# A change to a kernel

A Trainium2 kernel in raw Bass. Each change is traced through the code before it is run; then its result is given, and at the end why.

## The inputs

From the reference program:

~~~python
kernel_name = 'mk_seq_preln_d2_jaxref_r8_53b847'
~~~

The reference program's inputs, by name, type and shape:

~~~text
L0_attn_x: float32 [4, 1024, 128]
L0_attn_W_kv: float32 [128, 32]
L0_attn_g_kv: float32 [32]
L0_attn_W_kdec: float32 [32, 128]
L0_attn_W_vdec: float32 [32, 128]
L0_attn_W_q: float32 [128, 64]
L0_attn_W_qdec: float32 [64, 128]
L0_attn_W_krope: float32 [128, 512]
L0_attn_W_qrope: float32 [64, 512]
L0_attn_W_o: float32 [128, 128]
L0_ffn_router_w: float32 [128, 8]
L0_ffn_router_b: float32 [8]
L0_ffn_w1: float32 [8, 128, 1024]
L0_ffn_w2: float32 [8, 512, 128]
L1_attn_Wqkv: float32 [384, 128]
L1_attn_bqkv: float32 [384]
L1_attn_Wout: float32 [128, 128]
L1_attn_bout: float32 [128]
L1_attn_Wgate: float32 [128, 128]
L1_attn_bgate: float32 [128]
L1_attn_pos_bias: float32 [38, 16]
L1_ffn_ln_gamma: float32 [128]
L1_ffn_ln_beta: float32 [128]
L1_ffn_abel_w: float32 [128, 128]
L1_ffn_abel_b: float32 [128]
L1_ffn_moe_gate_w: float32 [128, 8]
L1_ffn_moe_gate_b: float32 [8]
L1_ffn_ew1: float32 [8, 128, 256]
L1_ffn_eb1: float32 [8, 256]
L1_ffn_ew2: float32 [8, 256, 128]
L1_ffn_eb2: float32 [8, 128]
L1_ffn_gens: float32 [3, 128, 128]
L1_ffn_gc_w: float32 [256, 1]
L1_ffn_gc_b: float32 [1]
~~~

## The kernel

This version passes the check below. Parts that the changes do not touch are left out, as marked.

~~~python
import numpy as np
import concourse.bass as bass
from concourse import mybir
from collections import namedtuple
from contextlib import ExitStack
F32 = mybir.dt.float32
F32R = mybir.dt.float32r
BF16 = mybir.dt.bfloat16
U32 = mybir.dt.uint32
ALU = mybir.AluOpType
ACT = mybir.ActivationFunctionType
AX = mybir.AxisListType
B, T, D = 4, 1024, 128
NT = B * T // 128
OFFS = sorted(set(range(33)) | {48, 64, 96, 128, 192})
NEG = -1.0e30
SCALE0 = float(1.0 / np.sqrt(np.float32(40.0)))
# ... lines 18 to 21 left out
FULL0 = -(-((B - 1) * T - 8 * 127) // 128)
# ... lines 23 to 25 left out
    def wait_ge(self, sem, n):
        n += sem.base
        if n > self.met.get(sem.h.name, 0):
            self.met[sem.h.name] = n
            self.eng.wait_ge(sem.h, n)
# ... lines 31 to 35 left out
Work = namedtuple("Work", "kind n at slot before")
class Order:
    def __init__(self, slots):
        self.slots, self.log, self.count, self.items = slots, {r: [] for r in slots}, {}, []
    def add(self, kind, *at, ring=None):
        n = self.count[kind] = self.count.get(kind, 0) + 1
        slot = before = None
        if ring:
            log, size = self.log[ring], self.slots[ring]
            slot, before = len(log) % size, log[-size] if len(log) >= size else None
            log.append((kind, n))
        w = Work(kind, n, at, slot, before)
        self.items.append(w)
        return w
def run_beside(main, side, late, ratio):
    k = -float(late)
    alive = True
    for _ in main:
# ... lines 54 to 60 left out
    for _ in side:
        pass
def all_of(*parts):
    for part in parts:
        for _ in part:
            pass
class Program:
    def __init__(self, nc, ctx, a, out):
        self.nc, self.ctx, self.a, self.out = nc, ctx, a, out
        self.sems = {}
# ... lines 71 to 78 stand in the diff
        self.low = self.sb(ctx, "low", [128, 2048])
        self.mid = self.sb(ctx, "mid", [128, 2048])
        self.ident = self.sb(ctx, "ident", [128, 128])
        self.stats = self.sb(ctx, "stats", [128, 8, 6])
        self.mv = self.sb(ctx, "mv", [128, 8, 2])
        self.rs = self.sb(ctx, "rs", [128, 8])
        self.half = self.sb(ctx, "half", [128, 8])
        self.barriers = 0
    def sem(self, name):
        if name not in self.sems:
            self.sems[name] = Signal(self.ctx.enter_context(self.nc.semaphore(name)), 0)
        return self.sems[name]
    def again(self, name, old, value):
        self.sems[name] = Signal(self.sem(old).h, self.sem(old).base + value)
    def follow(self, kind, old):
        n = self.order.count[old] * (2 if old in BY_HALF else 1)
        self.again("pe_" + kind, "pe_" + old, n)
        self.again("rd_" + kind, "rd_" + old, n)
    def made(self, kind):
        return self.sem("pe_" + kind)
    def done(self, kind):
        return self.sem("rd_" + kind)
    def sb(self, st, name, shape, dt=F32):
# ... lines 102 to 122 left out
def ln_apply(p, ve, dst, src, some):
    for i in some:
        ins = ve.tensor_scalar(dst[:, i, :], src[:, i, :], p.mv[:, i, 0:1], p.rs[:, i:i + 1], ALU.subtract, ALU.mult)
    return ins
BY_HALF = ("st", "rope")
def free_half(p, lane, w, h):
    if w.before:
        kind, n = w.before
# ... lines 131 to 138 left out
CAP, RW0 = B * T + 128, 132
class Route0:
    loads = ("rw", "iota", "rb", "tri", "one", "base", "first", "idn")
    def __init__(self, p, st):
# ... lines 143 to 147 left out
        self.lg, self.m8, self.d8, self.ex, self.oh, self.pa = (sb(n, [128, 4, 8]) for n in ("lg0", "m80", "d80", "ex0", "oh0", "pa0"))
        self.hot = sb("hot0", [128, 32], BF16)
        self.tri, self.one = sb("tri16", [128, 128], BF16), sb("one16", [128, 128], BF16)
        self.i8, self.fi, self.sm, self.posf = sb("i80", [128, 4, 8], U32), sb("fi0", [128, 4]), sb("sm0", [128, 4]), sb("posf0", [128, 4])
        self.posu, self.share = [sb(f"posu0{q}", [128, 4], U32) for q in range(3)], sb("share", [128, 32])
        self.xr, self.xT = [], []
        self.n, self.slot = {}, {}
    def more_room(self, p, st):
        for q in (1, 2):
            self.xr.append(p.sb(st, f"xr{q}", [128, 4, RW0]))
            self.xT.append(p.sb(st, f"xrT{q}", [128, 512]))
    def pieces(self, o, b, h):
        o.add("ln1", b, h)
        yield
        self.n[b, h] = o.add("ln2", b, h).n
# ... lines 163 to 175 stand in the diff
            o.add("send0", b, h, i)
            yield
def room0(w):
    return max(0, 2 * (w.at[0] - B + 1) + w.at[1] + 1) if w.at[0] == B - 1 else 0
def route0_tensor(p, r, pe, te, w):
    s, S, m, q = w.slot, p.S, r.small, room0(w)
    if w.kind == "rT":
        pe.wait_ge(p.sem("v_xr"), w.n)
        turn_over(te, p, S[s], r.xr[q][:, :, 0:128], 4).then_inc(p.made("rT").h, 1)
    elif w.kind == "rl":
        pe.wait_ge(p.sem("d_r0"), 16 * len(r.loads))
        pe.wait_ge(p.done("rT"), w.n)
        for i in range(4):
            ins = te.matmul(S[s][:, 8 * i:8 * i + 8], r.xT[q][:, 128 * i:128 * i + 128], m["rw"][:], start=True, stop=True)
        ins.then_inc(p.made("rl").h, 1)
    elif w.kind == "rk":
# ... lines 192 to 197 left out
        ins.then_inc(p.made("rk").h, 1)
def route0_scalar(p, r, act, se, w):
    if w.kind == "rT":
        act.wait_ge(p.made("rT"), w.n)
        if not room0(w):
            act.wait_ge(p.made("wo"), 2 * (w.at[0] + 1))
            if w.n > 1:
                act.wait_ge(p.made("rl"), w.n - 1)
        se.activation(r.xT[room0(w)][:], p.S[w.slot][:, 0:512], ACT.Copy).then_inc(p.done("rT").h, 1)
    elif w.kind == "rhot":
        act.wait_ge(p.sem("v_negmax"), w.n)
        se.activation(r.ex[:], r.d8[:], ACT.Exp).then_inc(p.sem("a_ex").h, 1)
def route0_vector(p, r, dve, ve, w):
    S, s, m, q = p.S, w.slot, r.small, room0(w)
    n = 8 * w.at[0] + 4 * w.at[1]
    if w.kind == "rn":
# ... lines 214 to 216 left out
        if not q:
            dve.wait_ge(p.sem("v_spin"), min(8 * B, 4 * (2 * w.at[0] + w.at[1] + 4)))
# ... lines 219 to 222 left out
    elif w.kind == "rl":
        dve.wait_ge(p.made("rl"), w.n)
        ve.tensor_tensor(r.lg[:], S[s][:, 0:32].rearrange("p (n e) -> p n e", e=8),
                         m["rb"][:, None, :].broadcast_to([128, 4, 8]), ALU.add).then_inc(p.done("rl").h, 1)
        dve.wait_ge(p.done("rl"), w.n)
# ... lines 228 to 239 left out
            ve.tensor_copy(r.one[:], m["one"][:])
        ve.tensor_copy(r.hot[:], r.oh[:].rearrange("p n e -> p (n e)")).then_inc(p.sem("v_hot").h, 1)
    elif w.kind == "rpos":
        s = r.slot["rk", w.at[0], w.at[1]]
        dve.wait_ge(p.made("rk"), w.n)
        dve.then(ve.tensor_tensor(r.pa[:], S[s][:, 0:32].rearrange("p (n e) -> p n e", e=8), m["base"][:, None, :].broadcast_to([128, 4, 8]), ALU.add))
        ve.tensor_tensor(m["base"][:], m["base"][:], S[s][:, 64:72], ALU.add).then_inc(p.done("rk").h, 1)
        dve.then(ve.tensor_tensor(r.pa[:], r.pa[:], r.oh[:], ALU.mult))
        dve.then(ve.tensor_reduce(r.posf[:], r.pa[:], AX.X, ALU.add))
        ve.tensor_copy(r.posu[q][:], r.posf[:]).then_inc(p.sem("v_pos0").h, 1)
        dve.wait_ge(p.sem("a_ex"), w.n)
        dve.then(ve.tensor_reduce(r.sm[:], r.ex[:], AX.X, ALU.add))
        dve.then(ve.reciprocal(r.share[:, n:n + 4], r.sm[:]))
def route0_gpsimd(p, r, pool, ge, w):
    if w.kind == "send0":
        q, i = room0(w), w.at[2]
        half = 2 * w.at[0] + w.at[1]
# ... lines 257 to 263 stand in the diff
NEXT = {(3, 0): ("ln1",), (3, 2): ("ln2",), (3, 5): ("ln3",), (3, 6): ("ln4",), (3, 8): ("xnT",), (3, 10): ("kv",),
        (4, 0): ("kv2",), (4, 3): ("kv3",), (4, 4): ("kvT",), (4, 6): ("v",), (4, 10): ("cq",), (5, 2): ("ck",)}
TURNS = {}
for n, (name, i) in enumerate((("cq", 0), ("cq", 1), ("ck", 0), ("ck", 1))):
    for later, kind in enumerate(("rope", "spin", "high", "low")):
        at = 8 + 4 * n + later
        TURNS.setdefault((at // 12, at % 12), []).append((kind, name, i))
ROUTES = [((2, 3), (2, 4), (2, 6), (2, 8), (2, 10), (3, 0), (3, 2), (3, 4), (3, 5), (3, 6), (3, 7)),
          ((6, 4), (6, 5), (6, 7), (6, 9), (6, 11), (7, 1), (7, 3), (7, 4), (7, 5), (7, 6), (7, 7))]
class Attn0:
    names = ("wkd", "wvd", "wo0")
    def __init__(self, p, st, route):
        self.route = route
# ... lines 277 to 283 left out
        self.R = {n: sb("rope_" + n, [128, 512]) for n in ("cq", "ck")}
        self.cos, self.sin = within(p.low, 0, T), within(p.low, T, T)
        self.mqk, self.mask, self.eye = sb("mqk", [128, 128]), sb("mask", [128, 128], BF16), sb("eye", [128, 128], BF16)
        self.xnT = within(p.mid, 0, T)
        self.kvs, self.kvT = sb("kvs", [128, 8, 32]), within(p.mid, T, T)
        self.CH = {n: within(p.big, 2 * T * i, 2, T, dt=F32R) for i, n in enumerate(("cq", "ck"))}
        self.RH = {n: within(p.big, 4 * T + 4 * T * i, 2, 2, T, dt=F32R) for i, n in enumerate(("cq", "ck"))}
        self.Q = [sb(f"Qp{i}", [128, 2, T], F32R) for i in range(4)]
        self.K = [sb(f"Kp{i}", [128, 2, T], F32R) for i in range(4)]
        self.V = [sb(f"V{i}", [128, 8, 16, 9]) for i in range(2)]
        self.P = [sb(f"P{i}", [128, 2, 512]) for i in range(NP0)]
        self.mx, self.mT = sb("mx", [128, 2, 8]), sb("mT", [16, 128], F32R)
        self.oT, self.rec = sb("oT", [128, 512]), sb("rec", [128, 8, 2])
        self.at, self.aT = sb("at", [128, 8, 128]), sb("aT", [128, 512])
        route.xr.append(self.tB[:].rearrange("p h d -> p (h d)")[:, 0:4 * RW0].rearrange("p (n w) -> p n w", w=RW0))
        route.xT.append(self.aT)
        self.ln = {}
        self.items = self.order(p.order)
    def order(self, o):
        start = len(o.items)
        pend, tails = [], []
# ... lines 305 to 334 stand in the diff
                        tails.pop(0)
                    yield
        def beside(u, step):
            b, n = u // 8 + 1, u // 4 + 1
            for h in range(2):
                if u >= 8 and (u % 8, step) in ROUTES[h]:
# ... lines 341 to 356 stand in the diff
              ("low", "ck", 1), "v")
        for i in range(12 + EARLY):
            maxima(i // 12, i % 12)
        for u in range(NU):
            for step, _ in enumerate(attend(u)):
                i = 12 * (u + 1) + step + EARLY
                if i // 12 <= NU:
                    maxima(i // 12, i % 12)
# ... lines 365 to 367 left out
        while pend:
# ... lines 369 to 374 left out
def blocks(w, pair):
    first = w.at[3] // 128
    some = [n for n in ((0, 3), (1, 2))[pair] if n >= first]
    return some, 2 - len(some)
def diagonal(w):
    u, qh, kb = w.at[:3]
    return 8 * u + kb + 1 if kb >= 4 * qh else 0
def rope_room(k, w):
    return (k.P[4], k.P[5]) if w.n in (2, 4) else (k.tA, k.tB)
def ship(k, u, name, high, dst, h):
    r, q = 16 * (2 * u % 8 + h), 8 * (2 * u % 16 + h)
    rope, content = k.RH[name][r:r + 16].bitcast(F32), k.CH[name][q:q + 8].bitcast(F32)
    for at, many, src in ((64, 2, rope[:, high]), (96, 1, content[:, high:high + 1]), (104, 2, content),
                          (0, 4, rope.rearrange("p a b t -> p (a b) t"))):
        yield dst[at:at + many * src.shape[0], h, :].bitcast(F32), src
def attn0_sync(p, k, f0, sp, ye):
# ... lines 391 to 394 left out
    for t, n in ((k.cos[:], "cos"), (k.sin[:], "sin"), (k.R["ck"][:], "wkr"), (k.mqk[:], "mqk")):
        ye.dma_start(t, a[n]).then_inc(p.sem("d_c").h, 16)
    for b in range(1, B):
# ... lines 398 to 400 left out
    for u in range(NU):
# ... lines 402 to 404 left out
        for name, tiles, high in (("cq", k.Q, 0), ("ck", k.K, 1)):
            dst = tiles[u % 4]
            if group:
                sp.wait_ge(p.sem("g_rope_l"), 4 * group - (2 if name == "cq" else 0))
            else:
                sp.wait_ge(p.sem("v_rope_l"), 2 if name == "cq" else 4)
            sp.wait_ge(p.done(name), b + 1)
            for h in range(1 if u == 1 or (u == 0 and name == "ck") else 2):
                for rows, src in ship(k, u, name, high, dst, h):
                    ye.dma_start(rows, src).then_inc(p.sem(f"d_{name[1]}{u % 4}").h, 16)
    for u in range(NU - 4, NU):
        shipped(p, sp, u, "cq", "ck")
# ... lines 417 to 430 left out
def attn0_tensor(p, k, pe, te):
    S, A, W = p.S, p.A, k.W
    for w in k.items:
        s = w.slot
        if w.kind not in BY_HALF:
            free_slot(p, pe, w)
        if w.kind in ("rT", "rl", "rk"):
            route0_tensor(p, k.route, pe, te, w)
        if w.kind == "xnT":
            pe.wait_ge(p.sem("d_id"), 16)
            pe.wait_ge(p.sem("v_xn"), w.n)
            turn_over(te, p, S[s], k.xn, 8).then_inc(p.made("xnT").h, 1)
        elif w.kind == "fuse":
            pe.wait_ge(p.sem("d_wf"), 16 * 3)
            te.matmul(S[s][:, 0:512], k.wqT[:], k.P[0][0:64, 0, :], start=True, stop=True)
            te.matmul(S[s][:, 512:640], k.wqT[:], k.P[2][0:64, 0, 0:128], start=True, stop=True).then_inc(p.made("fuse").h, 1)
        elif w.kind == "kv":
            pe.wait_ge(p.done("xnT"), w.n)
            pe.wait_ge(p.sem("d_w"), WEIGHTS0)
            for i in range(8):
                ins = te.matmul(S[s][:, 32 * i:32 * i + 32], k.xnT[:, 128 * i:128 * i + 128], k.wkv[:], start=True, stop=True)
            ins.then_inc(p.made("kv").h, 1)
        elif w.kind == "kvT":
            pe.wait_ge(p.sem("v_kvn"), w.n)
            turn_over(te, p, S[s][0:32, :], k.kvs, 8).then_inc(p.made("kvT").h, 1)
        elif w.kind in ("cq", "ck"):
            if w.kind == "cq":
                pe.wait_ge(p.done("xnT"), w.n)
                pe.wait_ge(p.done("fuse"), 1)
            else:
                pe.wait_ge(p.done("kvT"), w.n)
                pe.wait_ge(p.sem("v_weights"), 1)
            weight, src = (k.wqd, k.xnT) if w.kind == "cq" else (W["wkd"], k.kvT)
# ... lines 464 to 467 left out
        elif w.kind == "v":
            pe.wait_ge(p.done("kvT"), w.n)
            pe.wait_ge(p.sem("v_weights"), 1)
            for i in range(8):
                c = slice(128 * i, 128 * i + 128)
                ins = te.matmul(S[s][:, c], k.kvT[:, c], W["wvd"][:], start=True, stop=True)
            ins.then_inc(p.made("v").h, 1)
        elif w.kind == "rope":
            b, g, name, i = w.at
            c = slice(512 * i, 512 * i + 512)
            pe.wait_ge(p.done("xnT"), b + 1)
            pe.wait_ge(p.done("fuse"), 1)
            pe.wait_ge(p.sem("d_c"), CONSTS0)
            for e in range(2):
                m = 256 * g + 128 * e
                free_half(p, pe, w, e)
                te.matmul(S[s][:, 512 * e:512 * e + 512], k.R[name][:, m:m + 128], k.xnT[:, c], start=True, stop=True).then_inc(p.made("rope").h, 1)
        elif w.kind == "mx":
            u, qt, head = w.at
            Q, K, n = k.Q[u % 4], k.K[u % 4], 128 * (qt + 1)
            pe.wait_ge(p.sem("g_ones"), 1)
            pe.wait_ge(p.sem("v_weights"), 1)
            shipped(p, pe, u, "cq", "ck")
            for half in range(2):
# ... lines 492 to 494 left out
                te.matmul(S[s][:, 512 * half:512 * half + many], Q[0:120, h, 128 * qt:128 * qt + 128],
                          K[0:120, h, lo:lo + many], start=True, stop=not last)
                if last:
                    at = 512 * half + many
                    ins = te.matmul(S[s][:, at - 128:at], k.eye[:], k.mask[:], start=False, stop=True)
            ins.then_inc(p.made("mx").h, 1)
        elif w.kind == "mxT":
            pe.wait_ge(p.done("mx"), 12 * w.n)
            te.transpose(S[s][0:16, 0:128], k.mx[:].rearrange("p h n -> p (h n)"), p.ident[:]).then_inc(p.made("mxT").h, 1)
        elif w.kind == "st":
            u, qh, kb, c = w.at
            Q, K = k.Q[u % 4], k.K[u % 4]
# ... lines 507 to 524 stand in the diff
                    for h in range(2 if reached else 0):
                        o, c = 64 * pair + 32 * h, 256 * qh + 128 * skipped
                        moving = k.P[(e.n - 1) % NP0][:, h, :].rearrange("p (n q) -> p n q", q=128)[:, reached[0]:reached[-1] + 1:max(1, reached[-1] - reached[0]), :]
                        ins = te.matmul(A[u % 2][o:o + 9, c:256 * qh + 256], k.V[u // 8 % 2][:, kb, 2 * (u % 8) + h, :],
                                        moving, start=kb == 0, stop=kb == 4 * qh + (3 if pair == 0 else 2), tile_position=(0, o))
            ins.then_inc(p.made("pv").h, 1)
        elif w.kind == "oT":
            pe.wait_ge(p.done("ao"), w.n)
            for i in range(4):
                ins = te.transpose(S[s][:, 128 * i:128 * i + 128], k.oT[:, 128 * i:128 * i + 128], p.ident[:])
            ins.then_inc(p.made("oT").h, 1)
        elif w.kind == "aT":
            b, half = w.at
            pe.wait_ge(p.done("oT"), 8 * (b + 1))
            for i, n in enumerate((0, 1, 3, 2)):
                ins = te.transpose(S[s][:, 128 * i:128 * i + 128], k.at[:, 4 * half + n, :], p.ident[:])
            ins.then_inc(p.made("aT").h, 1)
        elif w.kind == "wo":
            pe.wait_ge(p.done("aT"), w.n)
            pe.wait_ge(p.sem("d_w"), WEIGHTS0)
            for i in range(4):
                c = slice(128 * i, 128 * i + 128)
                ins = te.matmul(S[s][:, c], k.aT[:, c], W["wo0"][:], start=True, stop=True)
            ins.then_inc(p.made("wo").h, 1)
def attn0_scalar(p, k, act, se):
    S, a = p.S, p.a
    se.dma_start(p.ident[:], a["ident"]).then_inc(p.sem("d_id").h, 16)
    for t, n in ((k.wqT[:], "wqT"), (k.P[0][0:64, 0, :], "wqr"), (k.P[2][0:64, 0, 0:128], "wqd")):
# ... lines 553 to 555 left out
    for w in k.items:
        s = w.slot
        if w.kind in ("rT", "rhot"):
            route0_scalar(p, k.route, act, se, w)
        if w.kind == "xnT":
            act.wait_ge(p.made("xnT"), w.n)
            if w.n > 1:
                act.wait_ge(p.made("rope"), 16 * (w.n - 1))
            se.activation(k.xnT, S[s][:], ACT.Copy).then_inc(p.done("xnT").h, 1)
        elif w.kind == "fuse":
            act.wait_ge(p.made("fuse"), 1)
            se.activation(k.R["cq"][:], S[s][:, 0:512], ACT.Copy)
            se.activation(k.wqd[:], S[s][:, 512:640], ACT.Copy).then_inc(p.done("fuse").h, 1)
        elif w.kind == "high":
# ... lines 570 to 574 left out
            se.activation(k.RH[name][:, 0 if name == "cq" else 1, :, 512 * i:512 * i + 512], rope_room(k, w)[0][:], ACT.Copy).then_inc(p.sem("a_rope").h, 1)
        elif w.kind == "kv":
            act.wait_ge(p.made("kv"), w.n)
            if w.n > 1:
                act.wait_ge(p.made("kvT"), w.n - 1)
            kv = S[s][:, 0:256].rearrange("p (n d) -> p n d", d=32)
            se.activation(k.kvs[:], kv, ACT.Copy).then_inc(p.done("kv").h, 1)
        elif w.kind == "kvT":
            act.wait_ge(p.made("kvT"), w.n)
            act.wait_ge(p.sem("g_kvT0"), 1)
            if w.n > 1:
                act.wait_ge(p.made("ck"), w.n - 1)
            se.activation(k.kvT[0:32, :], S[s][0:32, :], ACT.Copy).then_inc(p.done("kvT").h, 1)
        elif w.kind in ("cq", "ck"):
            act.wait_ge(p.made(w.kind), w.n)
            if w.n > 1:
                for u in range(8 * w.n - 12, 8 * w.n - 8):
                    shipped(p, act, u, w.kind)
            se.activation(k.CH[w.kind][:, 0 if w.kind == "cq" else 1, :], S[s][:], ACT.Copy).then_inc(p.sem("a_high").h, 1)
        elif w.kind == "v":
# ... lines 595 to 601 stand in the diff
                act.wait_ge(p.sem("v_rope_l"), 4)
                act.wait_ge(p.done("ck"), 1)
                for u, name, tiles, high in ((0, "ck", k.K, 1), (1, "cq", k.Q, 0), (1, "ck", k.K, 1)):
                    for rows, src in ship(k, u, name, high, tiles[u % 4], 1):
                        se.dma_start(rows, src).then_inc(p.sem(f"d_{name[1]}{u % 4}").h, 16)
# ... lines 607 to 619 stand in the diff
        elif w.kind == "aT":
            act.wait_ge(p.made("aT"), w.n)
            if w.n > 1:
                act.wait_ge(p.made("wo"), w.n - 1)
            if w.at[0] > 0 and w.at[1] == 0:
                act.wait_ge(p.made("rl"), 2 * w.at[0])
            se.activation(k.aT[:], S[s][:, 0:512], ACT.Copy).then_inc(p.done("aT").h, 1)
def attn0_vector(p, k, f0, dve, ve):
    S, x = p.S, p.x
    for A in p.A:
        ve.memset(A[:], 0.0).then_inc(p.sem("v_zero").h, 1)
    for w in k.items:
        s = w.slot
        if w.kind in ("rn", "rl", "rhot", "rpos"):
            route0_vector(p, k.route, dve, ve, w)
        elif w.kind == "ln1" and len(w.at) == 2:
            b, h = w.at
            dve.wait_ge(p.done("wo"), 2 * b + h + 1)
            dve.wait_ge(p.sem("v_mean"), k.route.n[b, h] - 1)
            ln_stats(p, dve, ve, x[:, 8 * b + 4 * h:8 * b + 4 * h + 4, :], 4)
        elif w.kind == "ln1":
            b = w.at[0]
            dve.wait_ge(p.sem("d_x" if b == 0 else "d_x2"), 16 * 2 if b == 0 else 16 * (B - 1))
# ... lines 643 to 664 left out
        elif w.kind == "tiles0":
            dve.wait_ge(p.sem("d_f0"), 16 * len(f0.loads))
            dve.wait_ge(p.made("rope"), 16 * B)
            dve.wait_ge(p.made("v"), B)
            dve.wait_ge(p.done("rk"), 2 * (B - 1))
            tiles0(p, dve, ve, f0, 0)
        elif w.kind == "kv2":
            dve.wait_ge(p.done("kv"), w.n)
# ... lines 673 to 684 left out
        elif w.kind in ("cq", "ck"):
            dve.wait_ge(p.sem("a_high"), 2 * w.n - (w.kind == "cq"))
# ... lines 687 to 689 left out
            high = 0 if w.kind == "cq" else 1
            ve.tensor_tensor(k.CH[w.kind][:, 1 - high, :], S[s][:], k.CH[w.kind][:, high, :].bitcast(F32),
                             ALU.subtract).then_inc(p.done(w.kind).h, 1)
        elif w.kind == "rope":
            c = slice(512 * w.at[3], 512 * w.at[3] + 512)
            dve.wait_ge(p.made("rope"), 2 * w.n - 1)
# ... lines 696 to 706 left out
            for e in range(2):
                dve.wait_ge(p.made("rope"), 2 * w.n - 1 + e)
                ve.tensor_tensor(tA[:, e, :], S[s][:, 512 * e:512 * e + 512], k.cos[:, c], ALU.mult)
                ve.tensor_tensor(tB[:, e, :], S[s][:, 512 * e:512 * e + 512], k.sin[:, c], ALU.mult).then_inc(p.done("rope").h, 1)
        elif w.kind == "spin":
            tA, tB = rope_room(k, w)
            dve.wait_ge(p.done("rope"), 2 * w.n)
            ve.tensor_tensor(tA[:, 0, :], tA[:, 0, :], tB[:, 1, :], ALU.subtract)
            ve.tensor_tensor(tA[:, 1, :], tA[:, 1, :], tB[:, 0, :], ALU.add).then_inc(p.sem("v_spin").h, 1)
        elif w.kind == "low" and w.n < 5:
            name, i = w.at[2:]
            c, high = slice(512 * i, 512 * i + 512), 0 if name == "cq" else 1
# ... lines 719 to 721 left out
        elif w.kind == "mx":
            u, qt, head = w.at
            if u:
                dve.wait_ge(p.made("mxT"), u)
            n = 128 * (qt + 1)
            dve.wait_ge(p.made("mx"), w.n)
            if qt >= 4:
                ins = ve.tensor_reduce(k.mx[:, head, qt:qt + 1], S[s][:, 0:n], AX.X, ALU.max)
            else:
                ins = ve.tensor_reduce(k.mx[:, :, qt], S[s][:].rearrange("p (h n) -> p h n", h=2)[:, :, 0:n], AX.X, ALU.max)
            ins.then_inc(p.done("mx").h, 1)
        elif w.kind == "mxT":
            u = w.at[0]
            dve.wait_ge(p.made("mxT"), w.n)
            if u:
                dve.wait_ge(p.sem(f"d_m{(u - 1) % 2}"), 16 * ((u - 1) // 2 + 1))
            ve.tensor_scalar(k.mT[:], S[s][0:16, 0:128], -1.0, None, ALU.mult).then_inc(p.done("mxT").h, 1)
        elif w.kind == "oT":
# ... lines 740 to 742 left out
            dve.wait_ge(p.made("oT"), w.n)
            dve.then(ve.reciprocal(k.rec[:, :, :, None], o[:, :, :, 8:9]))
            if u >= 8:
                dve.wait_ge(p.made("aT"), 2 * (u // 8))
            ve.tensor_tensor(k.at[:, :, 16 * r:16 * r + 16].rearrange("p n (h d) -> p n h d", h=2), o[:, :, :, 0:8],
                             k.rec[:, :, :, None].broadcast_to([128, 8, 2, 8]), ALU.mult).then_inc(p.done("oT").h, 1)
        elif w.kind == "wo":
            b, half = w.at
            xb = x[:, 8 * b + 4 * half:8 * b + 4 * half + 4, :].rearrange("p n d -> p (n d)")
            dve.wait_ge(p.made("wo"), w.n)
            ve.tensor_tensor(xb, xb, S[s][:, 0:512], ALU.add).then_inc(p.done("wo").h, 1)
def attn0_gpsimd(p, k, pool, ge):
    pool.then(ge.memset(p.half[:], -0.5))
    ge.memset(k.kvT, 0.0).then_inc(p.sem("g_kvT0").h, 1)
    for V in k.V:
        pool.then(ge.memset(V[:, :, :, 8:9], 1.0))
    for i in range(4):
        pool.then(ge.memset(k.K[i][96:128, :, :].bitcast(F32), 1.0))
    ge.memset(p.half[:], -0.5).then_inc(p.sem("g_ones").h, 1)
    for w in k.items:
# ... lines 763 to 771 left out
        elif w.kind == "low" and w.n > 4:
            name, i = w.at[2:]
            c, high = slice(512 * i, 512 * i + 512), 0 if name == "cq" else 1
            pool.wait_ge(p.sem("a_rope"), w.n)
            ge.tensor_tensor(k.RH[name][:, 1 - high, :, c], k.tA[:], k.RH[name][:, high, :, c].bitcast(F32), ALU.subtract).then_inc(p.sem("g_rope_l").h, 1)
        elif w.kind == "mxT":
            u = w.at[0]
            pool.wait_ge(p.done("mxT"), w.n)
            ge.dma_start(k.Q[u % 4][120:121, :, :].rearrange("p h (n d) -> p (h n) d", d=128).bitcast(F32),
                         k.mT[:].bitcast(F32)[:, None, :]).then_inc(p.sem(f"d_m{u % 2}").h, 16)
        elif w.kind == "st" and diagonal(w):
            u, qh, kb, c = w.at
            P = k.P[(w.n - 1) % NP0]
            pool.wait_ge(p.done("st"), 2 * w.n)
            ge.affine_select(P[:, :, c:c + 128], P[:, :, c:c + 128], [[0, 2], [1, 128]], ALU.is_ge, 0.0,
                             base=0, channel_multiplier=-1).then_inc(p.sem("g_causal").h, 1)
# ... lines 788 to 805 left out
class Ffn0:
    loads = ("thr", "upto", "tix", "t128", "pads")
    def __init__(self, p, st, route):
        def sb(name, shape, dt=F32):
            return p.sb(st, name, shape, dt)
        self.route = route
        self.ys = p.nc.dram_tensor("ys", (B * T, 128), F32, kind="Internal").ap()
        route.more_room(p, st)
        self.w1, self.w2 = within(p.big, 0, 8 * 1024), within(p.big, 8 * 1024, 8 * 512)
        self.small, at = {}, 0
# ... lines 816 to 822 left out
        self.cnt, self.nt, self.left, self.cs, self.jump, self.upto17, self.done, self.done128 = (within(p.mid, at, 8) for at in rest)
# ... lines 824 to 836 left out
        self.items = self.order(p.order)
    def order(self, o):
        start = len(o.items)
        def exponentials():
            o.add("gT", ring="S")
            for d in range(DEG - 1, 0, -1):
                o.add("ex", d, ring="S")
                yield
            o.add("fT", ring="S")
            for n in range(SQ):
                o.add("sq", n, ring="S")
                yield
            o.add("R", ring="S")
        one, two = (self.route.pieces(o, B - 1, h) for h in range(2))
        beside = {0: (one, two), 1: (one, two), 2: (one, two), 3: (one,), 4: (one, two), 5: (one, two), 6: (one, one, one, two),
                  7: (two, two, two, two)}
        for half in (one, one, two):
            next(half)
        steps = exponentials()
        for t in range(NE + DD):
            if t < NE:
                o.add("turn", t, ring="A")
                o.add("chose", t)
            for i in range(t + (t > 0), min(t + 2, NE)):
                o.add("pick", i)
            if 0 <= t - 1 < NE:
                o.add("up", t - 1, ring="S")
            if t >= DD:
                o.add("down", t - DD, ring="A")
# ... lines 866 to 873 left out
        all_of(one, two, steps)
        return o.items[start:]
SENT0 = 16 * (NT - NT // B)
def ffn0_sync(p, k, one, sp, ye):
# ... lines 878 to 899 left out
    sp.wait_ge(p.sem("d_sc3"), 16 * (NT // B))
# ... lines 901 to 904 left out
def ffn0_tensor(p, k, pe, te):
    S, A = p.S, p.A
    expert = {}
    for w in k.items:
        s = w.slot
        free_slot(p, pe, w)
        if w.kind in ("rT", "rl", "rk"):
# ... lines 912 to 939 left out
        elif w.kind == "turn":
            t = w.at[0]
            pe.wait_ge(p.sem(f"d_xg{t % NX}"), 16 * (t // NX + 1))
            te.transpose(A[s][:, 0:128], k.xg[t % NX][:, 0:128], p.ident[:]).then_inc(p.made("turn").h, 1)
# ... lines 944 to 950 left out
        elif w.kind == "down":
# ... lines 952 to 954 left out
            for j in range(4):
                ins = te.matmul(A[s][:, 0:128], k.hh[t % NH][:, 128 * j:128 * j + 128], k.wd[t % ND][:, 128 * j:128 * j + 128],
                                start=(j == 0), stop=(j == 3))
            ins.then_inc(p.made("down").h, 1)
def ffn0_scalar(p, k, act, se):
    S, A = p.S, p.A
    for w in k.items:
        s = w.slot
# ... lines 963 to 970 left out
        if w.kind in ("rT", "rhot"):
            route0_scalar(p, k.route, act, se, w)
        elif w.kind == "turn":
# ... lines 974 to 976 left out
            se.activation(k.xgT[(w.n - 1) % NH][:], A[s][:, 0:128], ACT.Copy).then_inc(p.done("turn").h, 1)
        elif w.kind == "up":
# ... lines 979 to 981 left out
            se.activation(k.th[(w.n - 1) % 2][:], S[s][:, 0:512], ACT.Tanh, scale=0.5).then_inc(p.sem("a_tanh").h, 1)
# ... lines 983 to 1039 left out
def ffn0_vector(p, k, one, dve, ve):
    S, A, x = p.S, p.A, p.x
    for w in k.items:
        s = w.slot
        if w.kind in ("rn", "rl", "rhot", "rpos"):
            route0_vector(p, k.route, dve, ve, w)
        elif w.kind == "ln1":
            b, h = w.at
            dve.wait_ge(p.done("wo"), 2 * b + h + 1)
            dve.wait_ge(p.sem("v_mean"), k.route.n[b, h] - 1)
            ln_stats(p, dve, ve, x[:, 8 * b + 4 * h:8 * b + 4 * h + 4, :], 4)
        elif w.kind == "ln2":
            if w.at[1]:
                dve.wait_ge(p.sem("v_xr"), 2 * B - 1)
            ln_mean(p, dve, ve, 4)
        elif w.kind == "tiles0":
            dve.wait_ge(p.done("rk"), 2 * B)
# ... lines 1057 to 1105 left out
        elif w.kind == "down":
# ... lines 1107 to 1110 left out
            ve.tensor_copy(k.yo[t % 4][:], A[s][:, 0:128]).then_inc(p.done("down").h, 1)
    share = k.route.share
    ve.tensor_scalar(share[:], share[:], 0.5, None, ALU.mult).then_inc(p.sem("v_share").h, 1)
def ffn0_gpsimd(p, k, one, pool, ge):
    for w in k.items:
# ... lines 1116 to 1133 left out
        elif w.kind == "down":
# ... lines 1135 to 1137 left out
            ge.indirect_dma_start(k.ys, bass.IndirectOffsetOnAxis(k.id[t % 8][:, 0:1], 0), k.yo[t % 4][:], None,
                                  bounds_check=B * T - 1, oob_is_err=False).then_inc(p.sem(f"d_ys{t % 4}").h, 16)
# ... lines 1140 to 1144 left out
class Route1:
    loads = ("mw", "mb", "base", "first", "idt", "cols")
    def __init__(self, p, st, first):
        def sb(name, shape, dt=F32):
            return p.sb(st, name, shape, dt)
        def two(name, shape, dt=F32):
# ... lines 1151 to 1155 left out
        self.n1, self.nT = two("n1", [128, G, 128]), sb("nT", [128, NC1, 128 * G])
        self.n2 = [two(f"n2{q}", [128, G, RW]) for q in range(NQ1)]
# ... lines 1158 to 1164 left out
        self.bank, self.placed = {}, set()
    def add(self, o, kind, *at, ring=None, banks=None):
        if (kind, *at) not in self.placed:
            self.placed.add((kind, *at))
            w = o.add(kind, *at, ring=ring)
            if ring:
                self.bank[kind, at[0]] = banks[w.slot]
# ... lines 1172 to 1177 left out
        bank = r.bank["lg1", c]
# ... lines 1179 to 1183 left out
        bank = r.bank["rank", c]
# ... lines 1185 to 1192 left out
def route1_scalar(p, r, act, se, w):
# ... lines 1194 to 1197 left out
    elif w.kind == "nT":
        act.wait_ge(p.made("nT"), c + 1)
        act.wait_ge(p.sem("d_r1"), 16 * len(r.loads))
        se.activation(r.nT[:, c, :], r.bank["nT", c][:, 0:128 * G], ACT.Identity, bias=r.small["cols"][:, 2:3],
                      scale=r.small["cols"][:, 1:2]).then_inc(p.done("nT").h, 1)
# ... lines 1203 to 1270 left out
    if w.kind in ("p1", "p2"):
# ... lines 1272 to 1283 left out
NQ = 4 * B * 2
NCH = 2 * B
# ... lines 1286 to 1292 left out
class Attn1:
    def __init__(self, p, st, route):
        self.route = route
        def sb(name, shape, dt=F32):
            return p.sb(st, name, shape, dt)
        def two(name, shape):
            return [sb(f"{name}{i}", shape) for i in range(2)]
        self.xn, self.xT = sb("xn1", [128, 4, 128]), sb("xT1", [128, WAY + T])
        self.kT, self.Qm, self.q = two("kT", [128, WAY + 512]), two("Qm", [128, 4, 512]), [within(p.mid, 512 * i, 512) for i in range(2)]
        self.gT, self.vt = [within(p.mid, 1024, 512), within(p.mid, 1536, 512), sb("gT2", [128, 512])], sb("vt", [128, 10, 128])
        self.Vo, self.VB = [within(p.big, 2560 * i, 5, 4, 128) for i in range(2)], [within(p.big, 5120 + 2304 * i, 16, 8, 18) for i in range(2)]
        self.prod, self.sc, self.mx, self.mn = two("prod", [128, 5, 128]), two("sc", [128, 16, 69]), two("mx1", [128, 16]), two("mn1", [128, 16])
# ... lines 1305 to 1309 left out
        self.at, self.ga = two("at1", [128, 4, 128]), within(p.big, 11776, 512)
        self.items = self.order(p.order, p.X)
    def order(self, o, X):
        start = len(o.items)
        slotted = ("vw", "aT1", "xT1", "wo1", "k1", "qg", "gg", "vt")
        self.slot = {}
        self.n = {}
        def piece(name, *at):
            w = o.add(name, *at, ring="X" if name in slotted else None)
            self.slot[name, at[0]], self.n[name, at[0]] = w.slot, w.n
        steps = {}
        for name, later, spot in STEPS1:
            steps.setdefault((later, spot), []).append((name, ()))
# ... lines 1323 to 1370 left out
def attn1_sync(p, k, one, f0, two, sp, ye):
    route = k.route
# ... lines 1373 to 1392 left out
    for n in two.loads:
        ye.dma_start(two.small[n][:], p.a[n]).then_inc(p.sem("d_f1").h, 16)
def attn1_tensor(p, k, one, pe, te):
    C, P, X, L, V = p.C, p.P, p.X, p.L, p.V
    pe.wait_ge(p.sem("d_a1"), LOADS1)
    for w in k.items:
        s = w.slot
        free_slot(p, pe, w)
        if w.kind in R1PE:
            route1_tensor(p, k.route, pe, te, w)
        elif w.kind == "xT1":
            pe.wait_ge(p.sem("v_xn"), B + w.n)
# ... lines 1405 to 1478 left out
def attn1_scalar(p, k, one, act, se):
    P, X = p.P, p.X
    for w in k.items:
        s = w.slot
        if w.kind in R1ACT:
# ... lines 1484 to 1499 left out
        elif w.kind == "qg":
# ... lines 1501 to 1505 left out
            se.activation(k.q[c % 2][:], X[s], ACT.Identity, bias=one.bq[:, 0:1], scale=one.ms[:, 4:5]).then_inc(p.done("qg").h, 1)
# ... lines 1507 to 1514 left out
        elif w.kind == "gg":
# ... lines 1516 to 1520 left out
            se.activation(k.gT[c % 3][:], X[s], ACT.Tanh, bias=one.bias[:, 0:1], scale=0.5).then_inc(p.done("gg").h, 1)
# ... lines 1522 to 1538 left out
        elif w.kind == "exp":
# ... lines 1540 to 1550 left out
            se.activation(k.pl[t % 5][:], k.sc[t % 2][:, :, 64:69], ACT.Exp).then_inc(p.sem("a_far").h, 1)
        elif w.kind == "pt":
# ... lines 1553 to 1556 left out
            se.activation(k.pt[t % 2][:], P[:], ACT.Copy).then_inc(p.done("pt").h, 1)
def attn1_vector(p, k, one, f0, dve, ve):
    C, X, L, V, x = p.C, p.X, p.L, p.V, p.x
# ... lines 1560 to 1566 left out
    for w in k.items:
        s = w.slot
        if w.kind in R1DVE:
# ... lines 1570 to 1592 left out
        elif w.kind == "fix":
            t = w.at[0]
            sc, mx = k.sc[t % 2], k.mx[t % 2]
# ... lines 1596 to 1599 left out
            ve.tensor_tensor(sc[:, :, 0:64], C[:].rearrange("p (h n) -> p h n", h=16), table, ALU.add).then_inc(p.done("sc").h, 1)
            dve.wait_ge(p.made("lo"), w.n)
            table = one.far[:, min(t % 8, 2), :].rearrange("p (h n) -> p h n", h=16)
            ve.tensor_tensor(sc[:, :, 64:69], L[:, 0:80].rearrange("p (n h) -> p h n", h=16), table, ALU.add).then_inc(p.done("lo").h, 1)
# ... lines 1604 to 1607 left out
            ve.tensor_tensor(sc[:, :, 64:69], sc[:, :, 64:69], mx[:, :, None].broadcast_to([128, 16, 5]), ALU.subtract).then_inc(p.sem("v_sub").h, 1)
# ... lines 1609 to 1640 left out
def attn1_gpsimd(p, k, one, pool, ge):
# ... lines 1642 to 1648 left out
    for w in k.items:
        if w.kind in R1POOL:
# ... lines 1651 to 1655 left out
        elif w.kind == "bo":
            c = w.at[0]
            xc = p.x[:, 4 * c:4 * c + 4, :]
            pool.wait_ge(p.sem("v_xn"), B + w.n)
# ... lines 1660 to 1695 left out
class Ffn1:
    def __init__(self, p, st, route, ahead):
        self.route, self.dd, self.loads, self.small = route, route.dd, ahead.loads, ahead.small
        def sb(name, shape, dt=F32):
            return p.sb(st, name, shape, dt)
        def two(name, shape, dt=F32):
# ... lines 1702 to 1725 left out
    def order(self, o, S, A):
# ... lines 1727 to 1829 left out
def ffn1_tensor(p, k, pe, te):
    S, A = p.S, p.A
# ... lines 1832 to 1834 left out
        if w.kind in R1PE:
# ... lines 1836 to 1872 left out
def ffn1_scalar(p, k, act, se):
    S = p.S
    cols = k.small["cols"]
    for w in k.items:
        s = w.slot
        if w.kind in R1ACT:
# ... lines 1879 to 1888 left out
        elif w.kind == "tiles":
# ... lines 1890 to 1895 left out
            se.activation(k.dd[:], k.dd[:], ACT.Tanh, scale=0.5).then_inc(p.sem("a_top").h, 1)
        elif w.kind == "turn1":
# ... lines 1898 to 1901 left out
            se.activation(k.xT[t % 4][:], S[s][:, 0:128], ACT.Identity, bias=cols[:, 2:3], scale=cols[:, 1:2]).then_inc(p.done("turn1").h, 1)
# ... lines 1903 to 1912 left out
        elif w.kind == "gate1":
# ... lines 1914 to 1917 left out
            se.activation(k.s0[u % 2][:], k.s0[u % 2][:], ACT.Tanh, bias=cols[:, 0:1], scale=0.5).then_inc(p.sem("a_gate").h, 1)
# ... lines 1919 to 1927 left out
def ffn1_vector(p, k, dve, ve):
    S, A, x = p.S, p.A, p.x
# ... lines 1930 to 1937 left out
    for w in k.items:
        s = w.slot
        if w.kind in R1DVE:
# ... lines 1941 to 1970 left out
        elif w.kind == "down1":
# ... lines 1972 to 1975 left out
            ve.tensor_tensor(k.yo[t % NY1][:, 0:129], A[s][:, 0:129], k.er[:, bass.ds(expert[t] * 129 + 16 * 129, 129)], ALU.add).then_inc(p.done("down1").h, 1)
# ... lines 1977 to 2002 left out
def ffn1_gpsimd(p, k, pool, ge):
    for w in k.items:
        if w.kind in R1POOL:
            route1_gpsimd(p, k.route, pool, ge, w)
        elif w.kind == "down1":
# ... lines 2008 to 2010 left out
            ge.indirect_dma_start(k.yq, bass.IndirectOffsetOnAxis(k.id[t % 8][:, 0:1], 0), k.yo[t % NY1][:], None,
                                    bounds_check=2 * B * T - 1, oob_is_err=False).then_inc(p.sem(f"d_yq{t % NY1}").h, 16)
# ... lines 2013 to 2030 left out
def program(nc, a, out):
    ctx = ExitStack()
    p = Program(nc, ctx, a, out)
    route = Route0(p, ctx)
# ... lines 2035 to 2039 left out
    two = Ahead2(p, ctx)
    one = Ahead1(p, ones)
# ... lines 2042 to 2048 left out
    for kind, old in (("xT1", "xnT"), ("aT1", "aT"), ("k1", "turn"), ("gg", "wo"), ("qg", "up"), ("vt", "kv"), ("vw", "down"), ("sc", "sq"),
                      ("lo", "rk"), ("pt", "gT"), ("av", "ex"), ("wo1", "rl"), ("nT", "fuse"), ("lg1", "kvT"), ("ab", "cq"), ("rank", "ck"),
                      ("fold", "st"), ("turn1", "mx"), ("up1", "v"), ("down1", "mxT")):
# ... lines 2052 to 2066 left out
    with ctx:
        block = ctx.enter_context(nc.Block())
        @block.sync
        def _(eng):
# ... lines 2071 to 2079 left out
        def _(eng):
# ... lines 2081 to 2089 left out
        def _(eng):
# ... lines 2091 to 2099 left out
        def _(eng):
# ... lines 2101 to 2109 left out
        def _(eng):
# ... lines 2111 to 2210 left out
~~~

## The check

Each version is built for the chip and then run in the instruction-level simulator with its race detector on. The run must end, and the outputs must be finite and agree with the reference within bounds. A version can fail by a data race, a semaphore race, a deadlock, NaN or inf, wrong values, a read of memory that it has not written, or a refusal by the build. The simulator fills memory that was never written with NaN and refuses most reads of bytes that still belong to an earlier tile. The race detector takes semaphore waits and drains, with what follows from them, as order. Queue order serves between TensorE's matmuls and transposes, except in the row-tile case below; on another engine it does not order a compute instruction's write after an earlier compute instruction's read, whatever the distance. It also counts as data races, when nothing orders them, two engines on one PSUM bank and 32-partition quadrant, reads included; two matmuls from different row tiles of one tiling mode into one bank and quadrant; and two Pool instructions in which different Q7 cores both read or both write the same 16 partitions, the cores being counted from each operand's start partition. A wait on an engine's compute instruction covers its earlier compute instructions. Most reads of SBUF or PSUM bytes last written under another tensor's name are refused, padding included.

## Change 1, to the kernel above

~~~diff
--- before.py
+++ after.py
@@ -71,8 +71,9 @@
         self.full, self.read = {}, {}
         self.S = [ctx.enter_context(nc.psum_tensor(f"S{i}", [128, 1024], F32)) for i in range(3)]
         self.A = [ctx.enter_context(nc.psum_tensor(f"A{i}", [128, 512], F32)) for i in range(2)]
-        self.order = Order({"S": 3, "A": 2, "C": 1, "P": 1, "L": 1, "V": 1, "X": 2})
+        self.order = Order({"M": 2, "E": 1, "S": 3, "A": 2, "C": 1, "P": 1, "L": 1, "V": 1, "X": 2})
         self.C, self.P, self.L, self.V = self.S[0], self.S[1], self.A[0], self.A[1]
+        self.E = self.S[2]
         self.X = [self.S[2][:, 512 * i:512 * i + 512] for i in range(2)]
         self.x = self.sb(ctx, "x", [128, NT, D])
         self.big = self.sb(ctx, "big", [128, 12288])
@@ -163,13 +164,13 @@
         yield
         o.add("rn", b, h)
         yield
-        o.add("rT", b, h, ring="S")
+        o.add("rT", b, h, ring="M")
         yield
-        self.slot["rl", b, h] = o.add("rl", b, h, ring="S").slot
+        self.slot["rl", b, h] = o.add("rl", b, h, ring="M").slot
         yield
         o.add("rhot", b, h)
         yield
-        self.slot["rk", b, h] = o.add("rk", b, h, ring="S").slot
+        self.slot["rk", b, h] = o.add("rk", b, h, ring="M").slot
         o.add("rpos", b, h)
         yield
         for i in range(4):
@@ -257,7 +258,7 @@
         pool.wait_ge(p.sem("v_pos0"), half + 1)
         pool.wait_ge(p.sem("v_xr"), half + 1)
         ge.indirect_dma_start(r.xs, bass.IndirectOffsetOnAxis(r.posu[q][:, i:i + 1], 0), r.xr[q][:, i, :], None).then_inc(p.sem("d_sc3" if q else "d_sc0").h, 16)
-LAG, FLUSH = 5, 4
+LAG = 4
 NP0 = 6
 NU = 8 * B
 EARLY = 3
@@ -305,30 +306,30 @@
         routes = {(b, h): self.route.pieces(o, b, h) for b in range(B - 1) for h in range(2)}
         def maxima(u, i):
             if i == 0 and u > 0:
-                o.add("mxT", u - 1, ring="S")
+                o.add("mxT", u - 1, ring="M")
             if u < NU:
-                o.add("mx", u, *pieces[i], ring="S")
+                o.add("mx", u, *pieces[i], ring="M")
         pieces = [(qt, h) for qt in range(7, -1, -1) for h in range(qt // 4 + 1)]
         def flush():
-            some = tuple(pend.pop(0) for _ in range(FLUSH))
-            u, qh, kb = some[-1].at[:3]
-            o.add("pv", u, qh, some)
+            two = (pend.pop(0), pend.pop(0))
+            u, qh, kb = two[1].at[:3]
+            o.add("pv", u, qh, two)
             if kb == 7:
                 tails.append(tail(u))
         def tail(u):
             o.add("ao", u)
             yield
-            o.add("oT", u, ring="S")
+            o.add("oT", u, ring="M")
             if u % 8 == 7:
                 for k in range(2):
                     yield
-                    o.add("aT", u // 8, k, ring="S")
+                    o.add("aT", u // 8, k, ring="M")
                     yield
-                    o.add("wo", u // 8, k, ring="S")
+                    o.add("wo", u // 8, k, ring="M")
         def attend(u):
             for qh in range(2):
                 for kb in range(4 * qh + 4):
-                    pend.append(o.add("st", u, qh, kb, max(0, 128 * (kb - 4 * qh)), ring="S"))
+                    pend.append(o.add("st", u, qh, kb, max(0, 128 * (kb - 4 * qh)), ring="E"))
                     if len(pend) == LAG:
                         flush()
                     if tails and next(tails[0], 0) == 0:
@@ -341,16 +342,16 @@
                     next(routes[b - 2, h])
             if b < B:
                 for kind in NEXT.get((u % 8, step), ()):
-                    o.add(kind, b, ring="S" if kind in ("xnT", "kv", "kvT", "v", "cq", "ck") else None)
+                    o.add(kind, b, ring="M" if kind in ("xnT", "kv", "kvT", "v", "cq", "ck") else None)
             if n < 2 * B:
                 for kind, name, i in TURNS.get((u % 4, step), ()):
-                    o.add(kind, n // 2, n % 2, name, i, ring="S" if kind == "rope" else None)
+                    o.add(kind, n // 2, n % 2, name, i, ring="M" if kind == "rope" else None)
         def first(*kinds):
             for kind in kinds:
                 if isinstance(kind, tuple):
-                    o.add(kind[0], 0, 0, *kind[1:], ring="S" if kind[0] == "rope" else None)
+                    o.add(kind[0], 0, 0, *kind[1:], ring="M" if kind[0] == "rope" else None)
                 else:
-                    o.add(kind, 0, ring="S" if kind in ("fuse", "xnT", "kv", "kvT", "v", "cq", "ck") else None)
+                    o.add(kind, 0, ring="M" if kind in ("fuse", "xnT", "kv", "kvT", "v", "cq", "ck") else None)
         first("fuse", "ln1", "ln2", "ln3", "ln4", "xnT", ("rope", "cq", 0), ("spin", "cq", 0), ("high", "cq", 0), "kv", ("rope", "cq", 1),
               ("spin", "cq", 1), ("high", "cq", 1), ("low", "cq", 0), "kv2", "cq", ("low", "cq", 1), ("rope", "ck", 0), ("spin", "ck", 0),
               ("high", "ck", 0), "kv3", "kvT", ("rope", "ck", 1), ("spin", "ck", 1), ("high", "ck", 1), ("low", "ck", 0), "ck",
@@ -507,18 +508,18 @@
             pe.wait_ge(p.sem(f"d_m{u % 2}"), 16 * (u // 2 + 1))
             for h in range(2):
                 free_half(p, pe, w, h)
-                te.matmul(S[s][:, 512 * h + c:512 * h + 512], K[0:121, h, 128 * kb:128 * kb + 128],
+                te.matmul(p.E[:, 512 * h + c:512 * h + 512], K[0:121, h, 128 * kb:128 * kb + 128],
                           Q[0:121, h, 512 * qh + c:512 * qh + 512], start=True, stop=True).then_inc(p.made("st").h, 1)
         elif w.kind == "pv":
-            u, qh, some = w.at
+            u, qh, two = w.at
             pe.wait_ge(p.done("v"), u // 8 + 1)
             pe.wait_ge(p.sem("v_zero"), 2)
             if u > 1:
                 pe.wait_ge(p.done("ao"), u - 1)
-            pe.wait_ge(p.done("st"), 2 * some[-1].n)
-            if diagonal(some[-1]):
-                pe.wait_ge(p.sem("g_causal"), diagonal(some[-1]))
-            for e in some:
+            pe.wait_ge(p.done("st"), 2 * two[1].n)
+            if diagonal(two[1]):
+                pe.wait_ge(p.sem("g_causal"), diagonal(two[1]))
+            for e in two:
                 kb = e.at[2]
                 for pair in range(2):
                     reached, skipped = blocks(e, pair)
@@ -595,7 +596,7 @@
             act.wait_ge(p.made("v"), w.n)
             act.wait_ge(p.sem("g_ones"), 1)
             if w.n > 2:
-                act.wait_ge(p.made("pv"), 24 * (w.n - 2))
+                act.wait_ge(p.made("pv"), 48 * (w.n - 2))
             se.activation(k.V[(w.n - 1) % 2][:, :, :, 0:8], S[s][:].rearrange("p (n h d) -> p n h d", n=8, h=16),
                           ACT.Copy).then_inc(p.done("v").h, 1)
             if w.n == 1:
@@ -607,13 +608,13 @@
         elif w.kind == "st":
             c = w.at[3]
             if w.n > NP0:
-                act.wait_ge(p.made("pv"), (w.n - NP0 - 1) // FLUSH + 1)
+                act.wait_ge(p.made("pv"), (w.n - NP0 + 1) // 2)
             for h in range(2):
                 act.wait_ge(p.made("st"), 2 * w.n - 1 + h)
-                se.activation(k.P[(w.n - 1) % NP0][:, h, c:512], S[s][:, 512 * h + c:512 * h + 512], ACT.Exp, scale=SCALE0).then_inc(p.done("st").h, 1)
+                se.activation(k.P[(w.n - 1) % NP0][:, h, c:512], p.E[:, 512 * h + c:512 * h + 512], ACT.Exp, scale=SCALE0).then_inc(p.done("st").h, 1)
         elif w.kind == "ao":
             u = w.at[0]
-            act.wait_ge(p.made("pv"), 3 * u + 3)
+            act.wait_ge(p.made("pv"), 6 * u + 6)
             if w.n > 1:
                 act.wait_ge(p.made("oT"), w.n - 1)
             se.activation(k.oT[:], p.A[u % 2][:], ACT.Copy).then_inc(p.done("ao").h, 1)
~~~

### Trace

1. The hunks, in order.
 - Program: rings M (2 slots) and E (1 slot) are added beside S (3); `self.E = self.S[2]`. No new PSUM is allocated.
 - Route0.pieces: rT, rl, rk move from ring S to ring M.
 - Constants: `LAG = 4`, FLUSH is gone.
 - Attn0.order: all S uses become M, except st, which becomes E. pv takes two st items.
 - attn0_tensor: st writes `p.E`; pv iterates `two`.
 - attn0_scalar: v waits `48 * (w.n - 2)`; st waits `(w.n - NP0 + 1) // 2` and reads `p.E`; ao waits `6 * u + 6`.

2. pv counts. `attend` adds 4 + 8 = 12 st per u, and flush takes pairs, so there are 6 pv per u and 48 per batch of eight u. Pairs never straddle u or qh, since 4 and 8 are even. `6 * u + 6` is the last pv of u, and `48 * (w.n - 2)` is the end of batch w.n - 2; for w.n = 3 that is 48. Both match.

3. P buffers. Does st n overwrite P before its pv has read it? st n reuses the buffer of st n - 6, which lies in pv ceil((n - 6)/2) = (n - 5)//2, and the code has (n - 6 + 1)//2. n = 7 gives 1, n = 8 gives 1, n = 9 gives 2, n = 384 gives 189, the pv holding st 377 and 378. Right.

4. Can that wait deadlock? With LAG 4, pv m is placed just after st 2m + 2. st 7 needs pv 1, placed after st 4; st 9 needs pv 2, placed after st 6. pv m waits `done("st")` at 4m, since done counts halves and two[1].n = 2m; those exponentials are of st 2m, earlier in ACT order. The causal wait takes the diagonal number of the pair's later member, and g_causal counts in Pool order, which covers the earlier one. The waits only point backwards.

5. st on E. `s = w.slot` is 0 for every st, but the matmul and the activation both address `p.E` = S[2], so the index is not used there. With size 1, `before` is the previous st, and `free_half(p, pe, w, h)` stands in front of each half's matmul. The body of free_half is partly left out; its call and argument show the hand-off intended.

6. Ring M within attn0. Slots 0 and 1 are S[0] and S[1], disjoint from S[2]. Each item's `before` is the item two back, and free_slot runs for every kind outside BY_HALF; rope calls free_half. Readers follow item order on ACT and DVE, so the wait is for an earlier item's reader. `r.slot["rk", ...]` keeps the M slot for rpos, which reads S[slot], the same tensor that rk wrote. In this phase the split of S into {0, 1} and {2} is consistent.

7. Who else uses S and the new rings? Ffn0.order still has `o.add("gT", ring="S")`, `o.add("ex", d, ring="S")`, `o.add("fT", ring="S")`, `o.add("sq", n, ring="S")`, `o.add("R", ring="S")` and `o.add("up", t - 1, ring="S")`. Size 3 gives S[0], S[1], S[2] in turn. The same order function calls `one, two = (self.route.pieces(o, B - 1, h) for h in range(2))`, whose rT, rl and rk now come from ring M, on S[0] and S[1]. Are the two rings tied together?

8. `Order.add` computes `slot, before = len(log) % size, log[-size] if len(log) >= size else None` with `log = self.log[ring]`. The M log holds only M items, and the S log only S items. In the passing version all of these sat in one log, so an up and an rl never shared a slot without a wait. Now rT, rl, rk wait at most for the M item two back; up, ex and sq wait at most for the S item three back. The first three S items of ffn0 have `before = None`, since attn0 no longer logs anything to S. Whether a phase barrier covers that start is in lines left out; the clash inside ffn0 does not depend on it.

9. Trips inside ffn0. pieces yields ln1, ln2, rn, rT, rl, rhot, rk + rpos, then sends. Before the loop, one has issued ln1 and ln2, and two has issued ln1. Reading `beside` per t (the lines that consume it are left out): t = 0 gives one rn; t = 1 one rT and two rn; t = 2 one rl and two rT; t = 4 one rk and two rl; t = 6 two rk. With M slots alternating from a: one.rT a, one.rl 1-a, two.rT a, one.rk 1-a, two.rl a, two.rk 1-a. Both S[0] and S[1] are written.
 In the same trips, up 0, up 1, up 2 and so on go to S, cycling over all three tensors.

10. up t writes `S[s]`, read by ACT's Tanh and by the later stages. PE can learn that the read is over from the next S item on that slot or from down t, two trips after up t. Apart from free_slot, rl waits `d_r0` and `done("rT")`, and rT waits `v_xr`; `done("rT")` covers ACT's reads before that copy and `v_xr` covers DVE's reads before that increment, not the later ones. In the other direction, rl's output in columns 0:32 is read by DVE (`done("rl")`), while PE, in order, goes on to following up items whose free_slot names only S items. Before rk's wait on the hot vector, those items can write the same S[0] or S[1].
 PE's own order serves between its writes, yet not between a PE write and an ACT or DVE read. The Trainium skill's PSUM page says that two engines on one bank and quadrant collide even at different columns, so the 32-column rl is no excuse.

11. free_slot's body is left out; it is handed only w, and w carries `before` from its own ring. Nothing printed maps M back to S. Boundaries to attn1's C, P, L, V, X rings existed already and are not altered.

12. Forecast. The attn0 part of the change is consistent in counts and slots. The fault is in ffn0: route pieces on ring M and the FFN on ring S both use S[0] and S[1] with separate logs, so PE writes banks that ACT or DVE still reads, and unread results may be overwritten. Wrong values would follow, but the unordered accesses to one PSUM bank are met first. A data race is expected.

Verdict before the run: it fails with a data race (chance of passing: 7 in 100).

### Result

The version failed with a data race.

~~~text
PsumBankConflict: PSUM bank conflict (core 0): Activation READ(S1) and the earlier PE WRITE(S1) both use PSUM bank 2, partitions 0-31, and nothing orders them: the earlier instruction is PE instruction #4005 and engine Activation is only synchronized with PE instructions through #4000.
Prior Instruction I-22756 :  PE Matmult out=[dt.float32@S1_set+384:[[1024, 128], [1, 128]]] in=[dt.float32@xgT1_set:[[128, 128], [1, 128]], dt.float32@we1_set+384:[[1024, 128], [1, 128]]] start_tensor_calc=True stop_tensor_calc=True tile_size=(128, 128) tile_position=(0, 0) 
Current Instruction I-8007 : ACT Activation wait:S[pe_rT]>=7 out=[dt.float32@xrT1_set:[[512, 128], [1, 512]]] in=[dt.float32@S1_set:[[1024, 128], [1, 512]], 0, 1, 0] func=ActivationFunctionType.Copy  update:S[rd_rT]++1
~~~

## Trying a fix

Steps 7 to 10 found it: up's PE matmul #4005 on `S1` and rT's activation waiting `pe_rT` at 7 share bank 2 through separate logs. The last batch's pieces need ring S, seeded from M and E, which also closes step 8's missing `before` entries.

~~~diff
--- before.py
+++ after.py
@@ -165,11 +165,12 @@
         o.add("rn", b, h)
         yield
-        o.add("rT", b, h, ring="M")
+        ring = "S" if b == B - 1 else "M"
+        o.add("rT", b, h, ring=ring)
         yield
-        self.slot["rl", b, h] = o.add("rl", b, h, ring="M").slot
+        self.slot["rl", b, h] = o.add("rl", b, h, ring=ring).slot
         yield
         o.add("rhot", b, h)
         yield
-        self.slot["rk", b, h] = o.add("rk", b, h, ring="M").slot
+        self.slot["rk", b, h] = o.add("rk", b, h, ring=ring).slot
         o.add("rpos", b, h)
         yield
@@ -849,4 +850,7 @@
                 yield
             o.add("R", ring="S")
+        m = o.log["M"]
+        last = [m[-2 + len(m) % 2], m[-1 - len(m) % 2], o.log["E"][-1]]
+        o.log["S"] += (last + last)[:5]
         one, two = (self.route.pieces(o, B - 1, h) for h in range(2))
         beside = {0: (one, two), 1: (one, two), 2: (one, two), 3: (one,), 4: (one, two), 5: (one, two), 6: (one, one, one, two),
~~~

All Ffn0 items on the three tensors again share one log. The seed names the last user of each tensor and has five entries, so Ffn0 starts on slot 2, as it did with 923 earlier items in the passing version. attn0 keeps M, E and pairs. The risks are left-out waits tied to the old ring or the old pv count, and a handling of `before` that differs from the likely one. A pass is expected. Chance of passing: 87 in 100.

The patched version passed the check.

The run confirms the shared log inside ffn0; the patched version was not run on a chip. The patch cures the fault and keeps M, E and pairs of st in attn0. It gives up ring M for rT, rl and rk of the last batch. The seed of `o.log["S"]` was not tested alone, so its need is unproven, and its effect rests on free_slot's left-out body. The count 923 holds.

## Why change 1 failed

The rule comes from the message and from the Trainium skill's PSUM page: two engines on one bank and quadrant must be ordered. Before the change one S log held the FFN items and the route pieces, so `before` named the slot's earlier user for `free_slot`, whose body is left out.

A chip would meet the same fault: by that page an overlap in time gives status 1004 and wrong data, and an up that lands before ACT's read overwrites the transposed rows. Not run.

The trace in hindsight. Steps 7 and 8 decided it: two logs over the same tensors. Step 10 worked the case through rl; the reported pair is rT's read by ACT against up's matmul, the same mechanism.

Step 4 has a false statement: "pv m is placed just after st 2m + 2" holds to m = 191. With 384 st, pv 192 would need st 386; it can only come from the `while pend:` drain. Step 11 has another: free_slot is not handed only w, since the printed calls are `free_slot(p, pe, w)`, and `p` holds the rings and the tensors.

The 189 in step 3 and the M slot sequence in step 9 recompute. Steps 5 and 11 rested on the unseen bodies of free_half and free_slot, and step 10 on unseen down and rk lines. Step 8's doubt about the start of ffn0 stays open: the patched version seeds the S log, so its pass does not show whether other waits already cover that start.

To carry over. When a change splits one slot ring into several over the same PSUM tensors, list every phase that calls a shared helper and check that all users of a tensor in that phase still log to one ring or are ordered by other waits. Check the hand-over from the phase before in the same way.
